# Edge phase of a GNN layer: comparison scratch in per-tile slots, a wait before the source ids are refilled, and GpSimd semaphore targets held in registers

A Trainium2 kernel in raw Bass, reviewed for correctness before it was run.

## The reference

~~~python
import numpy as np
import jax
import jax.numpy as jnp
def _softmax(x, axis=-1):
    return jax.nn.softmax(x, axis=axis)
def _gelu(x):
    return jax.nn.gelu(x, approximate=True)
def _silu(x):
    return jax.nn.silu(x)
def _sigmoid(x):
    return jax.nn.sigmoid(x)
def _layernorm(x, axis=-1, eps=1e-05):
    m = jnp.mean(x, axis=axis, keepdims=True)
    v = jnp.var(x, axis=axis, keepdims=True)
    return (x - m) / jnp.sqrt(v + eps)
def _scatter_add(tgt, idx, src, axis=0):
    return tgt.at[idx].add(src)
def _segment_sum(src, seg, n):
    return jax.ops.segment_sum(src, seg, n)
kernel_name = 'mk_gnn_preln_d1_gnn_r64_24cd24'
def setup_inputs(seed: int=0):
    np.random.seed(seed)
    _w = jnp.asarray
    def _rec_inputs():
        import jax
        import jax.numpy as jnp
        _gk = jax.random.key(seed)
        x = -0.000202 + 1 * jax.random.normal(jax.random.fold_in(_gk, 1), (100000, 128), jnp.float32)
        src = jax.random.randint(jax.random.fold_in(_gk, 2), (25000,), 0, 100000, jnp.int32)
        dst = jax.random.randint(jax.random.fold_in(_gk, 3), (25000,), 0, 100000, jnp.int32)
        _o = jnp.argsort(dst, stable=True)
        src = src[_o]
        dst = dst[_o]
        edge_attr_50 = 0.000154925 + 1.00009 * jax.random.normal(jax.random.fold_in(_gk, 11), (25000, 50), jnp.float32)
        edge_weight = jax.random.uniform(jax.random.fold_in(_gk, 13), (25000,), jnp.float32, 0.0, 0.999998)
        return (x, src, dst, edge_attr_50, edge_weight)
    x, src, dst, edge_attr_50, edge_weight = _rec_inputs()
    def _L0_gnn_setup():
        import jax, jax.numpy as jnp
        import numpy as np
        N_NODES = 50000
        N_EDGES = 12500
        HIDDEN = 128
        NUM_FILTERS = 128
        NUM_GAUSSIANS = 50
        key = jax.random.key(seed)
        ks = jax.random.split(key, 8)
        h = jax.random.normal(ks[0], (N_NODES, HIDDEN), dtype=jnp.float32)
        edge_index = jax.random.randint(ks[1], (2, N_EDGES), 0, N_NODES, dtype=jnp.int64)
        edge_weight = jax.random.uniform(ks[2], (N_EDGES,), dtype=jnp.float32)
        edge_attr = jax.random.normal(ks[3], (N_EDGES, NUM_GAUSSIANS), dtype=jnp.float32)
        s1 = 1.0 / np.sqrt(NUM_GAUSSIANS)
        s2 = 1.0 / np.sqrt(NUM_FILTERS)
        s3 = 1.0 / np.sqrt(HIDDEN)
        mlp_w1 = jax.random.normal(ks[4], (NUM_GAUSSIANS, NUM_FILTERS), dtype=jnp.float32) * s1
        mlp_b1 = jnp.zeros((NUM_FILTERS,), dtype=jnp.float32)
        mlp_w2 = jax.random.normal(ks[5], (NUM_FILTERS, HIDDEN), dtype=jnp.float32) * s2
        mlp_b2 = jnp.zeros((HIDDEN,), dtype=jnp.float32)
        lin_w = jax.random.normal(ks[6], (HIDDEN, HIDDEN), dtype=jnp.float32) * s3
        lin_b = jnp.zeros((HIDDEN,), dtype=jnp.float32)
        return {'h': h, 'edge_index': edge_index, 'edge_weight': edge_weight, 'edge_attr': edge_attr, 'mlp_w1': mlp_w1, 'mlp_b1': mlp_b1, 'mlp_w2': mlp_w2, 'mlp_b2': mlp_b2, 'lin_w': lin_w, 'lin_b': lin_b}
    _L0_gnn_all = _L0_gnn_setup()
    _L0_gnn_in = {k: v for k, v in _L0_gnn_all.items() if k in ('mlp_w1', 'mlp_b1', 'mlp_w2', 'mlp_b2', 'lin_w', 'lin_b')}
    del _L0_gnn_all
    return {'x': x, 'src': src, 'dst': dst, 'edge_attr_50': edge_attr_50, 'edge_weight': edge_weight, 'L0_gnn_mlp_w1': _L0_gnn_in['mlp_w1'], 'L0_gnn_mlp_b1': _L0_gnn_in['mlp_b1'], 'L0_gnn_mlp_w2': _L0_gnn_in['mlp_w2'], 'L0_gnn_mlp_b2': _L0_gnn_in['mlp_b2'], 'L0_gnn_lin_w': _L0_gnn_in['lin_w'], 'L0_gnn_lin_b': _L0_gnn_in['lin_b']}
def reference(x, src, dst, edge_attr_50, edge_weight, L0_gnn_mlp_w1, L0_gnn_mlp_b1, L0_gnn_mlp_w2, L0_gnn_mlp_b2, L0_gnn_lin_w, L0_gnn_lin_b):
    import jax
    import jax.numpy as jnp
    def _L0_gnn_ref(h, edge_index, edge_weight, edge_attr, mlp_w1, mlp_b1, mlp_w2, mlp_b2, lin_w, lin_b):
        import jax, jax.numpy as jnp
        import numpy as np
        N_NODES = 50000
        N_EDGES = 12500
        HIDDEN = 128
        NUM_FILTERS = 128
        NUM_GAUSSIANS = 50
        W = jax.nn.relu(edge_attr @ mlp_w1 + mlp_b1) @ mlp_w2 + mlp_b2
        src = edge_index[0]
        dst = edge_index[1]
        messages = W * h[dst]
        agg = jax.ops.segment_sum(messages, src, num_segments=h.shape[0])
        h_new = h + agg
        return h_new @ lin_w + lin_b
    edge_index = jnp.stack([src, dst])
    h = jnp.maximum(_layernorm(x, axis=-1), 0.0)
    x = x + _L0_gnn_ref(h, edge_index, edge_weight, edge_attr_50, L0_gnn_mlp_w1, L0_gnn_mlp_b1, L0_gnn_mlp_w2, L0_gnn_mlp_b2, L0_gnn_lin_w, L0_gnn_lin_b)
    return x
_drawn_inputs = setup_inputs
def setup_inputs(seed=0):
    import zlib
    import numpy as np
    out = dict(_drawn_inputs(seed))
    spreads = {'L0_gnn_mlp_b1': (0.0, 0.399), 'L0_gnn_mlp_b2': (0.0, 0.297), 'L0_gnn_lin_b': (0.0, 0.1)}
    factors = {}
    for name, (base, spread) in spreads.items():
        noise = np.random.default_rng([zlib.crc32(name.encode()), seed]).standard_normal(out[name].shape)
        drawn = base * np.exp(spread * noise) if base else spread * noise
        out[name] = jnp.asarray(drawn.astype(out[name].dtype))
    for name, factor in factors.items():
        out[name] = (out[name] * factor).astype(out[name].dtype)
    return out
~~~

## The kernel before

This version failed with a data race:

~~~text
RaceCondition: Single-core race (core 0)
WRITE(eqs) without proper synchronization with prior op WRITE(eqs) which is DVE instruction #1962, but this WRITE is only synchronized with DVE instructions through #1960.
Prior Instruction I-1713 : DVE TensorScalarPtr wait:S[rows_ready]>=1 out=[dt.float32@eqs_set:[[384, 128], [1, 384]], dt.float32@clash_set:[[8, 128], [1, 1]]] in=[dt.float32@ps_set+2048:[[4096, 128], [1, 384]], dt.float32@srcg_set+2:[[12, 128], [1, 1]], dt.float32@before_set:[[384, 128], [1, 384]]] op0=AluOpType.is_equal reverse0=False op1=AluOpType.mult reverse1=False apply_transpose=False is_tensor_scalar_addr=False is_scalar_tensor_tensor=True is_tensor_tensor_scan=False negate_second_output=False 
Current Instruction I-1714 : DVE TensorScalarPtr out=[dt.float32@eqs_set:[[384, 128], [1, 384]], dt.float32@clash_set+1:[[8, 128], [1, 1]]] in=[dt.float32@ps_set+2176:[[4096, 128], [1, 384]], dt.float32@srcg_set+3:[[12, 128], [1, 1]], dt.float32@before_set:[[384, 128], [1, 384]]] op0=AluOpType.is_equal reverse0=False op1=AluOpType.mult reverse1=False apply_transpose=False is_tensor_scalar_addr=False is_scalar_tensor_tensor=True is_tensor_tensor_scan=False negate_second_output=False 
~~~

~~~python
from contextlib import ExitStack
import concourse.bass as bass
from concourse import mybir
P = 128
F32 = mybir.dt.float32
BF16 = mybir.dt.bfloat16
I32 = mybir.dt.int32
ALU = mybir.AluOpType
ACT = mybir.ActivationFunctionType
AX_X = mybir.AxisListType.X
D = 128
QUAD = 4
BATCH = 16
QUADS = BATCH // QUAD
XSLOTS = 4
EPS = 1e-5
IN_FLIGHT = 3
TOP = 8
ACT_NORM = 2
def node_tiles(nodes):
    return -(-nodes // (P * BATCH)) * BATCH
def edge_tiles(edges):
    return -(-edges // (P * QUAD)) * QUAD
def build(nc, x, src_cols, src_rows, dst_cols, attr_t, w1, b1, w2, b2, lin_w, lin_b, y_dram, out):
    NT = x.shape[0] // P
    NB = NT // BATCH
    ET = src_cols.shape[1]
    NG = ET // QUAD
    GAUSS = attr_t.shape[0]
    DUMP = x.shape[0]
    WINDOW = IN_FLIGHT - 1
    NBL = NB // XSLOTS
    assert NB % XSLOTS == 1 and NG % 2 == 1
    with ExitStack() as ctx:
        def sb(name, shape, dt=F32):
            return ctx.enter_context(nc.sbuf_tensor(name, shape, dt))
        def sem(name):
            return ctx.enter_context(nc.semaphore(name))
        ident = sb("ident", [P, P])
        ones = sb("ones", [P, P])
        before = sb("before", [P, (WINDOW + 1) * P])
        below = sb("below", [P, P])
        slot_row = sb("slot_row", [P, P])
        slot_row_i = sb("slot_row_i", [P, P], I32)
        dump4_i = sb("dump4_i", [P, QUAD], I32)
        dump4 = sb("dump4", [P, QUAD])
        edge_no_i = sb("edge_no_i", [P, ET], I32)
        edge_no = sb("edge_no", [P, ET])
        eps = sb("eps", [P, 1])
        zero_rows = sb("zero_rows", [P, QUAD * D])
        w1_sb = sb("w1_sb", [GAUSS, D])
        w2_sb = sb("w2_sb", [P, D])
        lw_sb = sb("lw_sb", [P, D])
        b1_sb = sb("b1_sb", [P, 1])
        b2_sb = sb("b2_sb", [P, 1])
        lb3 = sb("lb3", [3, D])
        lb_res = sb("lb_res", [3, D])
        lb_part = sb("lb_part", [3, 3, D], BF16)
        lb_sel = sb("lb_sel", [3, QUAD, D], BF16)
        ones3 = sb("ones3", [3, P], BF16)
        src_i = sb("src_i", [P, ET], I32)
        src_f = sb("src_f", [P, WINDOW + ET])
        dst_i = sb("dst_i", [P, ET], I32)
        xs = sb("xs", [P, XSLOTS, BATCH, D])
        hn = sb("hn", [P, 2, BATCH, D])
        hT = sb("hT", [P, QUADS, QUAD * P])
        stat = sb("stat", [P, 2, BATCH, 6])
        chain = sb("chain", [P, 2, 8, BATCH])
        gx = sb("gx", [P, 2, QUAD, D])
        gidx = sb("gidx", [P, 2, QUAD], I32)
        xdst = sb("xdst", [P, ET, D])
        attr = sb("attr", [GAUSS, 2, QUAD * P])
        z_sb = sb("z_sb", [P, 2, QUAD * P])
        hTe = sb("hTe", [P, 2, QUAD * P])
        msg = sb("msg", [P, 2, QUAD * P])
        ysb = sb("ysb", [P, 2, QUAD, D])
        srcg = sb("srcg", [P, 2, WINDOW + QUAD])
        clash = sb("clash", [P, 2, QUAD])
        eqs = sb("eqs", [P, (WINDOW + 1) * P])
        off = sb("off", [P, 2, QUAD])
        sidx = sb("sidx", [P, 2, QUAD], I32)
        keys = sb("keys", [P, ET])
        top = sb("top", [P, TOP])
        pos = sb("pos", [P, 6, TOP])
        cnt = sb("cnt", [P, 8])
        slow_i = sb("slow_i", [P, 1], I32)
        onehot = sb("onehot", [P, TOP, P])
        lkey = sb("lkey", [P, 4])
        lidx = sb("lidx", [P, 1], I32)
        lsrc_i = sb("lsrc_i", [P, 1], I32)
        rsrc = sb("rsrc", [P, 4])
        same = sb("same", [P, P])
        ridx = sb("ridx", [P, 1], I32)
        ry = sb("ry", [P, D])
        rsum = sb("rsum", [P, D])
        ps = ctx.enter_context(nc.psum_tensor("ps", [P, 8, QUAD * P], F32))
        const_made = sem("const_made")
        ones_set = sem("ones_set")
        loaded = sem("loaded")
        prep = sem("prep")
        x_loaded = [sem(f"x_loaded{s}") for s in range(XSLOTS)]
        out_stored = [sem(f"out_stored{s}") for s in range(XSLOTS)]
        dump_stored = sem("dump_stored")
        chain_step = sem("chain_step")
        var_ready = sem("var_ready")
        sd_ready = sem("sd_ready")
        rstd_ready = sem("rstd_ready")
        hn_by_dve = sem("hn_by_dve")
        hn_by_act = sem("hn_by_act")
        turned = [sem(f"turned{q}") for q in range(QUADS)]
        relu_done = [sem(f"relu_done{q}") for q in range(QUADS)]
        lin_done = [sem(f"lin_done{q}") for q in range(QUADS)]
        added = [sem(f"added{q}") for q in range(QUADS)]
        gidx_ready = sem("gidx_ready")
        gathered = [sem(f"gathered{s}") for s in range(2)]
        xdst_ready = sem("xdst_ready")
        attr_loaded = [sem(f"attr_loaded{s}") for s in range(2)]
        e_chain = sem("e_chain")
        e_var = sem("e_var")
        e_sd = sem("e_sd")
        e_rstd = sem("e_rstd")
        e_hn = sem("e_hn")
        e_turned = sem("e_turned")
        e_hT = sem("e_hT")
        z_done = sem("z_done")
        z_relu = sem("z_relu")
        w_done = sem("w_done")
        msg_ready = sem("msg_ready")
        y_done = sem("y_done")
        y_ready = sem("y_ready")
        y_stored = [sem(f"y_stored{s}") for s in range(2)]
        srcg_ready = sem("srcg_ready")
        rows_ready = sem("rows_ready")
        clash_ready = sem("clash_ready")
        sidx_step = sem("sidx_step")
        sidx_ready = sem("sidx_ready")
        scattered = [sem(f"scattered{k}") for k in range(QUAD)]
        pack_step = sem("pack_step")
        counts_ready = sem("counts_ready")
        base_ready = sem("base_ready")
        onehot_ready = sem("onehot_ready")
        list_ready = sem("list_ready")
        lidx_ready = sem("lidx_ready")
        l_gathered = sem("l_gathered")
        slow_ready = sem("slow_ready")
        r_src = sem("r_src")
        r_row = sem("r_row")
        r_step = sem("r_step")
        r_same = sem("r_same")
        r_sum = sem("r_sum")
        r_ready = sem("r_ready")
        r_scattered = sem("r_scattered")
        r_y = sem("r_y")
        x_by_part = x.rearrange("(p t) f -> p (t f)", t=NT)
        out_by_part = out[0:DUMP, :].rearrange("(p t) f -> p (t f)", t=NT)
        y_by_group = y_dram.rearrange("(g t p) f -> g p t f", t=QUAD, p=P)
        BL = BATCH * D
        block = ctx.enter_context(nc.Block())
        N_CONST = 6
        N_LOADS = 8
        PREP = 16 * N_LOADS
        @block.sync
        def _(sp):
            sp.dma_start(dst_i[:, :], dst_cols).then_inc(loaded, 16)
            def load(i, s):
                b = i * XSLOTS + s
                sp.dma_start(xs[:, s, :, :].rearrange("p t f -> p (t f)"),
                             x_by_part[:, bass.ts(b, BL)]).then_inc(x_loaded[s], 16)
            def store(i, s):
                b = i * XSLOTS + s
                sp.wait_ge(added[QUADS - 1], b + 1)
                sp.dma_start(out_by_part[:, bass.ts(b, BL)],
                             xs[:, s, :, :].rearrange("p t f -> p (t f)")).then_inc(out_stored[s], 16)
            load(0, 0)
            sp.dma_start(lw_sb[:, :], lin_w).then_inc(loaded, 16)
            sp.dma_start(lb3[:, :], lin_b.to_broadcast([3, D])).then_inc(loaded, 16)
            load(0, 1)
            load(0, 2)
            sp.dma_start(src_i[:, :], src_cols).then_inc(loaded, 16)
            sp.dma_start(w1_sb[:, :], w1).then_inc(loaded, 16)
            sp.dma_start(w2_sb[:, :], w2).then_inc(loaded, 16)
            sp.dma_start(b1_sb[:, :], b1).then_inc(loaded, 16)
            sp.dma_start(b2_sb[:, :], b2).then_inc(loaded, 16)
            sp.wait_ge(ones_set, 1)
            sp.dma_start(out[DUMP:DUMP + QUAD * P, :].rearrange("(p t) f -> p (t f)", t=QUAD),
                         zero_rows[:, :]).then_inc(dump_stored, 16)
            def step(i, s, more):
                store(i, s)
                if more:
                    before_s = (s + XSLOTS - 1) % XSLOTS
                    sp.wait_ge(out_stored[before_s], 16 * (i + 1 if s else i))
                    load(i + 1 if s else i, before_s)
            with sp.Fori(0, NBL - 1) as i:
                for s in range(XSLOTS):
                    step(i, s, True)
            for b in range((NBL - 1) * XSLOTS, NB):
                step(b // XSLOTS, b % XSLOTS, b + XSLOTS - 1 < NB)
            def load_attr(g, s):
                sp.dma_start(attr[:, s, :], attr_t[:, bass.ts(g, QUAD * P)]).then_inc(attr_loaded[s], 16)
            def edge_step(g, s, more):
                if more:
                    sp.wait_ge(z_done, g + 1)
                    load_attr(g + 2, s)
                sp.wait_ge(y_ready, g + 1)
                sp.dma_start(y_by_group[g], ysb[:, s, :, :]).then_inc(y_stored[s], 16)
            load_attr(0, 0)
            load_attr(1, 1)
            with sp.Fori(0, NG // 2 - 1) as i:
                for s in range(2):
                    edge_step(i * 2 + s, s, True)
            for g in range(NG - 3, NG):
                edge_step(g, g % 2, g + 2 < NG)
            for s in range(2):
                sp.wait_ge(y_stored[s], 16 * ((NG + 1 - s) // 2))
            sp.wait_ge(slow_ready, 1)
            slow = sp.value_load(slow_i[0:1, 0:1], min_val=0, max_val=1)
            with sp.If(slow == 1):
                with sp.Fori(0, ET) as t:
                    sp.wait_ge(r_scattered, 16 * (t + 1))
                    sp.dma_start(ry[:, :], y_dram[bass.ts(t, P), :]).then_inc(r_y, 16)
        @block.gpsimd
        def _(pool):
            nc.gpsimd.memset(ident[:, :], 0.0).then_inc(const_made, 1)
            pool.wait_ge(const_made, 1)
            nc.gpsimd.affine_select(out=ident[:, :], in_=ident[:, :], compare_op=ALU.not_equal, fill=1.0,
                                    base=0, pattern=[[-1, P]], channel_multiplier=1).then_inc(const_made, 1)
            nc.gpsimd.iota(slot_row_i[:, :], [[1, P]], base=0, channel_multiplier=0).then_inc(const_made, 1)
            nc.gpsimd.iota(dump4_i[:, :], [[P, QUAD]], base=DUMP, channel_multiplier=1).then_inc(const_made, 1)
            nc.gpsimd.iota(edge_no_i[:, :], [[P, ET]], base=1, channel_multiplier=1).then_inc(const_made, 1)
            pool.wait_ge(ones_set, 2)
            nc.gpsimd.affine_select(out=before[:, WINDOW * P:], in_=before[:, WINDOW * P:],
                                    compare_op=ALU.is_gt, fill=0.0, base=0, pattern=[[-1, P]],
                                    channel_multiplier=1)
            nc.gpsimd.affine_select(out=below[:, :], in_=below[:, :], compare_op=ALU.is_gt, fill=0.0,
                                    base=0, pattern=[[1, P]], channel_multiplier=-1).then_inc(const_made, 1)
            pool.wait_ge(loaded, PREP)
            def gather(g, s, n):
                nc.gpsimd.tensor_copy(gidx[:, s, :], dst_i[:, bass.ts(g, QUAD)]).then_inc(gidx_ready, 1)
                pool.wait_ge(gidx_ready, g + 1)
                pool.wait_ge(loaded, PREP)
                for k in range(QUAD):
                    nc.gpsimd.indirect_dma_start(
                        gx[:, s, k, :], None, x,
                        bass.IndirectOffsetOnAxis(ap=gidx[:, s, k:k + 1], axis=0)).then_inc(gathered[s], 16)
            def put(g, s, n):
                pool.wait_ge(gathered[s], 16 * QUAD * (n + 1))
                nc.gpsimd.tensor_copy(xdst[:, bass.ts(g, QUAD), :].rearrange("p t f -> p (t f)"),
                                      gx[:, s, :, :].rearrange("p t f -> p (t f)")).then_inc(xdst_ready, 1)
                pool.wait_ge(xdst_ready, g + 1)
            gather(0, 0, 0)
            with pool.Fori(0, NG // 2) as i:
                gather(i * 2 + 1, 1, i)
                put(i * 2, 0, i)
                gather(i * 2 + 2, 0, i + 1)
                put(i * 2 + 1, 1, i)
            put(NG - 1, 0, NG // 2)
            for s in range(XSLOTS):
                pool.wait_ge(out_stored[s], 16 * ((NB - s + XSLOTS - 1) // XSLOTS))
            pool.wait_ge(dump_stored, 16)
            def scatter(g, s):
                pool.wait_ge(y_ready, g + 1)
                pool.wait_ge(sidx_ready, g + 1)
                for k in range(QUAD):
                    if k < QUAD - 1:
                        pool.wait_ge(scattered[k + 1], 16 * g)
                    else:
                        pool.wait_ge(scattered[0], 16 * (g + 1))
                    pool.wait_ge(dump_stored, 16)
                    nc.gpsimd.indirect_dma_start(
                        out, bass.IndirectOffsetOnAxis(ap=sidx[:, s, k:k + 1], axis=0),
                        ysb[:, s, k, :], None, compute_op=ALU.add).then_inc(scattered[k], 16)
            with pool.Fori(0, NG // 2) as i:
                for s in range(2):
                    scatter(i * 2 + s, s)
            scatter(NG - 1, 0)
            for k in range(QUAD):
                pool.wait_ge(scattered[k], 16 * NG)
            pool.wait_ge(lidx_ready, 1)
            for s in range(2):
                pool.wait_ge(y_stored[s], 16 * ((NG + 1 - s) // 2))
            nc.gpsimd.indirect_dma_start(
                lsrc_i[:, :], None, src_rows,
                bass.IndirectOffsetOnAxis(ap=lidx[:, :], axis=0)).then_inc(l_gathered, 16)
            nc.gpsimd.indirect_dma_start(
                ry[:, :], None, y_dram,
                bass.IndirectOffsetOnAxis(ap=lidx[:, :], axis=0)).then_inc(l_gathered, 16)
            def add_sums(n):
                pool.wait_ge(r_ready, n + 1)
                pool.wait_ge(dump_stored, 16)
                nc.gpsimd.indirect_dma_start(
                    out, bass.IndirectOffsetOnAxis(ap=ridx[:, :], axis=0),
                    rsum[:, :], None, compute_op=ALU.add).then_inc(r_scattered, 16)
                pool.wait_ge(r_scattered, 16 * (n + 1))
            add_sums(0)
            slow = pool.value_load(slow_i[0:1, 0:1], min_val=0, max_val=1)
            with pool.If(slow == 1):
                with pool.Fori(0, ET) as t:
                    add_sums(t + 1)
        @block.tensor
        def _(pe):
            pe.wait_ge(const_made, 2)
            pe.wait_ge(prep, 100)
            def turn(b, h, q):
                pe.wait_ge(hn_by_dve, b * QUADS + q + 1)
                pe.wait_ge(hn_by_act, b * QUADS + q + 1)
                for k in range(QUAD):
                    last = nc.tensor.transpose(ps[:, q, k * P:(k + 1) * P], hn[:, h, q * QUAD + k, :], ident[:, :])
                last.then_inc(turned[q], 1)
            def lin(b, q):
                pe.wait_ge(relu_done[q], b + 1)
                pe.wait_ge(added[q], b)
                for k in range(QUAD):
                    nc.tensor.matmul(ps[:, QUADS + q, k * P:(k + 1) * P], hT[:, q, k * P:(k + 1) * P], lw_sb[:, :],
                                     start=(k == 0), stop=False, skip_group_check=True)
                nc.tensor.matmul(ps[:, QUADS + q, :], ones3[:, :], lb_sel[:, :, :].rearrange("p t f -> p (t f)"),
                                 start=False, stop=True, skip_group_check=True).then_inc(lin_done[q], 1)
            def node_batch(i, s):
                b = i * XSLOTS + s
                turn(b, s % 2, 0)
                for q in range(1, QUADS):
                    turn(b, s % 2, q)
                    lin(b, q - 1)
                lin(b, QUADS - 1)
            with pe.Fori(0, NBL) as i:
                for s in range(XSLOTS):
                    node_batch(i, s)
            node_batch(NBL, 0)
            def z(g, s, n):
                pe.wait_ge(attr_loaded[s], 16 * (n + 1))
                pe.wait_ge(z_relu, g)
                nc.tensor.matmul(ps[:, 0, :], w1_sb[:, :], attr[:, s, :], start=True, stop=True).then_inc(z_done, 1)
            def edge_group(g, s, n, more):
                pe.wait_ge(e_hn, g + 1)
                pe.wait_ge(e_hT, g)
                for k in range(QUAD):
                    last = nc.tensor.transpose(ps[:, 2, k * P:(k + 1) * P], hn[:, s, k, :], ident[:, :])
                last.then_inc(e_turned, 1)
                pe.wait_ge(z_relu, g + 1)
                pe.wait_ge(msg_ready, g)
                nc.tensor.matmul(ps[:, 1, :], w2_sb[:, :], z_sb[:, s, :], start=True, stop=True).then_inc(w_done, 1)
                pe.wait_ge(srcg_ready, g + 1)
                pe.wait_ge(clash_ready, g)
                for k in range(WINDOW + QUAD):
                    last = nc.tensor.transpose(ps[:, 4 + 2 * s + k // QUAD, (k % QUAD) * P:(k % QUAD + 1) * P],
                                               srcg[:, s, k:k + 1].to_broadcast([P, P]), ident[:, :])
                last.then_inc(rows_ready, 1)
                if more:
                    z(g + 1, 1 - s, n + s)
                pe.wait_ge(msg_ready, g + 1)
                pe.wait_ge(y_ready, g)
                for k in range(QUAD):
                    last = nc.tensor.matmul(ps[:, 3, k * P:(k + 1) * P], msg[:, s, k * P:(k + 1) * P], lw_sb[:, :],
                                            start=True, stop=True, skip_group_check=True)
                last.then_inc(y_done, 1)
            z(0, 0, 0)
            with pe.Fori(0, NG // 2) as i:
                for s in range(2):
                    edge_group(i * 2 + s, s, i, True)
            edge_group(NG - 1, 0, NG // 2, False)
            pe.wait_ge(counts_ready, 1)
            nc.tensor.matmul(ps[:, 0, 0:1], below[:, :], cnt[:, 0:1], start=True, stop=True)
            nc.tensor.matmul(ps[:, 0, 2:4], ones[:, :], cnt[:, 0:2], start=True, stop=True).then_inc(base_ready, 1)
            pe.wait_ge(onehot_ready, 1)
            for k in range(TOP):
                last = nc.tensor.matmul(ps[:, 1, 0:1], onehot[:, k, :], top[:, k:k + 1],
                                        start=(k == 0), stop=(k == TOP - 1))
            last.then_inc(list_ready, 1)
            def sums(n):
                pe.wait_ge(r_src, n + 1)
                nc.tensor.transpose(ps[:, 2, 0:P], rsrc[:, 0:1].to_broadcast([P, P]), ident[:, :]).then_inc(r_row, 1)
                pe.wait_ge(r_same, n + 1)
                nc.tensor.matmul(ps[:, 3, 0:D], same[:, :], ry[:, :], start=True, stop=True).then_inc(r_sum, 1)
            pe.wait_ge(l_gathered, 32)
            sums(0)
            slow = pe.value_load(slow_i[0:1, 0:1], min_val=0, max_val=1)
            with pe.If(slow == 1):
                with pe.Fori(0, ET) as t:
                    pe.wait_ge(r_y, 16 * (t + 1))
                    sums(t + 1)
        @block.scalar
        def _(act):
            act.wait_ge(prep, 100)
            def relu_quad(b, q):
                act.wait_ge(turned[q], b + 1)
                act.wait_ge(lin_done[q], b)
                nc.scalar.activation(hT[:, q, :], ps[:, q, :], ACT.Relu).then_inc(relu_done[q], 1)
            def root(b, h):
                act.wait_ge(var_ready, b + 1)
                nc.scalar.activation(chain[:, h, 5, :], chain[:, h, 4, :], ACT.Sqrt).then_inc(sd_ready, 1)
            def norm(b, s):
                act.wait_ge(x_loaded[s % XSLOTS], 16)
                act.wait_ge(rstd_ready, b + 1)
                for q in range(QUADS):
                    for k in range(ACT_NORM):
                        t = q * QUAD + k
                        last = nc.scalar.activation(hn[:, s % 2, t, :], xs[:, s, t, :], ACT.Identity,
                                                    bias=chain[:, s % 2, 7, t:t + 1], scale=chain[:, s % 2, 6, t:t + 1])
                    last.then_inc(hn_by_act, 1)
            root(0, 0)
            norm(0, 0)
            def node_step(i, s):
                b = i * XSLOTS + s
                for q in range(QUADS):
                    relu_quad(b, q)
                    if q == 2:
                        root(b + 1, (s + 1) % 2)
                norm(b + 1, (s + 1) % XSLOTS)
            with act.Fori(0, NBL) as i:
                for s in range(XSLOTS):
                    node_step(i, s)
            for q in range(QUADS):
                relu_quad(NB - 1, q)
            def relu_z(g, s):
                act.wait_ge(z_done, g + 1)
                nc.scalar.activation(z_sb[:, s, :], ps[:, 0, :], ACT.Relu, bias=b1_sb[:, 0:1]).then_inc(z_relu, 1)
            def e_root(g, s):
                act.wait_ge(e_var, g + 1)
                nc.scalar.activation(chain[:, s, 5, 0:QUAD], chain[:, s, 4, 0:QUAD], ACT.Sqrt).then_inc(e_sd, 1)
            def e_norm(g, s):
                act.wait_ge(e_rstd, g + 1)
                for k in range(QUAD):
                    last = nc.scalar.activation(hn[:, s, k, :], xdst[:, bass.ds(g * QUAD + k, 1), :].rearrange("p t f -> p (t f)"), ACT.Identity,
                                                bias=chain[:, s, 7, k:k + 1], scale=chain[:, s, 6, k:k + 1])
                last.then_inc(e_hn, 1)
            relu_z(0, 0)
            e_root(0, 0)
            e_norm(0, 0)
            for g in range(2):
                act.wait_ge(e_turned, g + 1)
                nc.scalar.activation(hTe[:, g, :], ps[:, 2, :], ACT.Relu).then_inc(e_hT, 1)
                relu_z(g + 1, 1 - g)
                e_root(g + 1, 1 - g)
                e_norm(g + 1, 1 - g)
                act.wait_ge(y_done, g + 1)
                nc.scalar.activation(ysb[:, g, :, :].rearrange("p t f -> p (t f)"), ps[:, 3, :],
                                     ACT.Copy).then_inc(y_ready, 1)
            def edge_step(g, s, n, more):
                act.wait_ge(e_turned, g + 1)
                nc.scalar.activation(hTe[:, s, :], ps[:, 2, :], ACT.Relu).then_inc(e_hT, 1)
                if more:
                    relu_z(g + 1, 1 - s)
                    e_root(g + 1, 1 - s)
                    e_norm(g + 1, 1 - s)
                act.wait_ge(y_done, g + 1)
                for k in range(QUAD):
                    act.wait_ge(scattered[k], 16 * (g - 1))
                act.wait_ge(y_stored[s], 16 * n)
                nc.scalar.activation(ysb[:, s, :, :].rearrange("p t f -> p (t f)"), ps[:, 3, :],
                                     ACT.Copy).then_inc(y_ready, 1)
            with act.Fori(1, NG // 2) as i:
                for s in range(2):
                    edge_step(i * 2 + s, s, i, True)
            edge_step(NG - 1, 0, NG // 2, False)
        @block.vector
        def _(dve):
            nc.vector.memset(zero_rows[:, :], 0.0).then_inc(ones_set, 1)
            nc.vector.memset(ones[:, :], 1.0)
            nc.vector.memset(below[:, :], 1.0)
            nc.vector.memset(before[:, :], 1.0).then_inc(ones_set, 1)
            nc.vector.memset(ones3[:, :], 1.0)
            nc.vector.memset(eps[:, :], EPS)
            nc.vector.memset(src_f[:, 0:WINDOW], -1.0)
            done = [0]
            def then(ins):
                done[0] += 1
                ins.then_inc(prep, 1)
                dve.wait_ge(prep, done[0])
            dve.wait_ge(loaded, PREP)
            dve.wait_ge(const_made, 5)
            nc.vector.tensor_copy(src_f[:, WINDOW:], src_i[:, :])
            nc.vector.tensor_copy(slot_row[:, :], slot_row_i[:, :])
            nc.vector.tensor_copy(dump4[:, :], dump4_i[:, :])
            nc.vector.tensor_copy(edge_no[:, :], edge_no_i[:, :])
            then(nc.vector.tensor_copy(lb_part[:, 0, :], lb3[:, :]))
            then(nc.vector.tensor_tensor(lb_res[:, :], lb3[:, :], lb_part[:, 0, :], ALU.subtract))
            then(nc.vector.tensor_copy(lb_part[:, 1, :], lb_res[:, :]))
            then(nc.vector.tensor_tensor(lb_res[:, :], lb_res[:, :], lb_part[:, 1, :], ALU.subtract))
            then(nc.vector.tensor_copy(lb_part[:, 2, :], lb_res[:, :]))
            then(nc.vector.tensor_scalar(lb_sel[:, 0, :], lb_part[:, 0, :], ident[0:3, 0:1], None, ALU.mult))
            for k in (1, 2):
                then(nc.vector.scalar_tensor_tensor(out=lb_sel[:, 0, :], in0=lb_part[:, k, :], scalar=ident[0:3, k:k + 1],
                                                    in1=lb_sel[:, 0, :], op0=ALU.mult, op1=ALU.add))
            for k in range(1, QUAD):
                then(nc.vector.tensor_copy(lb_sel[:, k, :], lb_sel[:, 0, :]))
            while done[0] < 100:
                done[0] += 1
            nc.vector.memset(cnt[:, 7:8], 0.0).then_inc(prep, 89)
            STEPS = 10
            def stats(tiles, h, sem_, b):
                for t, tile in enumerate(tiles):
                    last = nc.vector.bn_stats(stat[:, h, t, :], tile)
                last.then_inc(sem_, 1)
            def moments(n, h, sem_, var_sem, b):
                def after(k):
                    dve.wait_ge(sem_, b * STEPS + k)
                st = stat[:, h, 0:n, :]
                c = lambda r: chain[:, h, r, 0:n]
                after(1)
                nc.vector.tensor_tensor(c(1), st[:, :, 1], st[:, :, 4], ALU.subtract).then_inc(sem_, 1)
                nc.vector.tensor_tensor(c(2), st[:, :, 2], st[:, :, 5], ALU.add).then_inc(sem_, 1)
                nc.vector.tensor_tensor(c(0), st[:, :, 1], st[:, :, 4], ALU.add).then_inc(sem_, 1)
                after(2)
                nc.vector.scalar_tensor_tensor(out=c(3), in0=c(1), scalar=float(D // 4), in1=c(1),
                                               op0=ALU.mult, op1=ALU.mult).then_inc(sem_, 1)
                after(5)
                nc.vector.tensor_tensor(c(1), c(2), c(3), ALU.add).then_inc(sem_, 1)
                after(6)
                nc.vector.tensor_scalar(c(4), c(1), 1.0 / D, EPS, ALU.mult, ALU.add).then_inc(var_sem, 1)
            def rstd(n, h, sem_, var_sem, sd_sem, ready_sem, b):
                def after(k):
                    dve.wait_ge(sem_, b * STEPS + k)
                c = lambda r: chain[:, h, r, 0:n]
                dve.wait_ge(sd_sem, b + 1)
                nc.vector.reciprocal(c(1), c(5)).then_inc(sem_, 1)
                after(7)
                nc.vector.tensor_tensor(c(2), c(1), c(1), ALU.mult).then_inc(sem_, 1)
                after(8)
                nc.vector.scalar_tensor_tensor(out=c(3), in0=c(2), scalar=-0.5, in1=c(4),
                                               op0=ALU.mult, op1=ALU.mult).then_inc(sem_, 1)
                after(9)
                nc.vector.scalar_tensor_tensor(out=c(6), in0=c(3), scalar=1.5, in1=c(1),
                                               op0=ALU.add, op1=ALU.mult).then_inc(sem_, 1)
                after(10)
                nc.vector.scalar_tensor_tensor(out=c(7), in0=c(0), scalar=-0.5, in1=c(6),
                                               op0=ALU.mult, op1=ALU.mult).then_inc(ready_sem, 1)
                dve.wait_ge(ready_sem, b + 1)
            def node_stats(i, s):
                dve.wait_ge(x_loaded[s], 16 * (i + 1))
                stats([xs[:, s, t, :] for t in range(BATCH)], s % 2, chain_step, i * XSLOTS + s)
            def add_quad(b, s, q):
                dve.wait_ge(lin_done[q], b + 1)
                x_quad = xs[:, s, q * QUAD:(q + 1) * QUAD, :].rearrange("p t f -> p (t f)")
                nc.vector.tensor_tensor(x_quad, ps[:, QUADS + q, :], x_quad, ALU.add).then_inc(added[q], 1)
            def norm(b, s):
                for q in range(QUADS):
                    for k in range(ACT_NORM, QUAD):
                        t = q * QUAD + k
                        last = nc.vector.tensor_scalar(hn[:, s % 2, t, :], xs[:, s, t, :], chain[:, s % 2, 6, t:t + 1],
                                                       chain[:, s % 2, 7, t:t + 1], ALU.mult, ALU.add)
                    last.then_inc(hn_by_dve, 1)
            node_stats(0, 0)
            moments(BATCH, 0, chain_step, var_ready, 0)
            rstd(BATCH, 0, chain_step, var_ready, sd_ready, rstd_ready, 0)
            norm(0, 0)
            def node_step(i, s):
                b = i * XSLOTS + s
                h = (s + 1) % 2
                node_stats(i if s + 1 < XSLOTS else i + 1, (s + 1) % XSLOTS)
                add_quad(b, s, 0)
                moments(BATCH, h, chain_step, var_ready, b + 1)
                add_quad(b, s, 1)
                rstd(BATCH, h, chain_step, var_ready, sd_ready, rstd_ready, b + 1)
                norm(b + 1, (s + 1) % XSLOTS)
                add_quad(b, s, 2)
                add_quad(b, s, 3)
            with dve.Fori(0, NBL) as i:
                for s in range(XSLOTS):
                    node_step(i, s)
            for q in range(QUADS):
                add_quad(NB - 1, 0, q)
            def e_stats(g, s):
                dve.wait_ge(xdst_ready, g + 1)
                stats([xdst[:, bass.ds(g * QUAD + k, 1), :].rearrange("p t f -> p (t f)") for k in range(QUAD)], s, e_chain, g)
            def e_prepare(g, s):
                moments(QUAD, s, e_chain, e_var, g)
            def e_finish(g, s):
                rstd(QUAD, s, e_chain, e_var, e_sd, e_rstd, g)
            def sources(g, s):
                nc.vector.tensor_copy(srcg[:, s, :], src_f[:, bass.ds(g * QUAD, WINDOW + QUAD)]).then_inc(srcg_ready, 1)
            def clashes(g, s):
                dve.wait_ge(rows_ready, g + 1)
                rows = ps[:, 4 + 2 * s:6 + 2 * s, :].rearrange("p b c -> p (b c)")
                for k in range(QUAD):
                    last = nc.vector.scalar_tensor_tensor(
                        out=eqs[:, :], in0=rows[:, k * P:(k + WINDOW + 1) * P], scalar=srcg[:, s, WINDOW + k:WINDOW + k + 1],
                        in1=before[:, :], op0=ALU.is_equal, op1=ALU.mult, accum_out=clash[:, s, k:k + 1])
                last.then_inc(clash_ready, 1)
            def targets(g, s):
                dve.wait_ge(clash_ready, g + 1)
                own = srcg[:, s, WINDOW:]
                nc.vector.tensor_tensor(off[:, s, :], dump4[:, :], own, ALU.subtract).then_inc(sidx_step, 1)
                nc.vector.scalar_tensor_tensor(out=keys[:, bass.ds(g * QUAD, QUAD)], in0=clash[:, s, :], scalar=1.0,
                                               in1=edge_no[:, bass.ds(g * QUAD, QUAD)],
                                               op0=ALU.min, op1=ALU.mult).then_inc(sidx_step, 1)
                dve.wait_ge(sidx_step, g * 3 + 1)
                nc.vector.scalar_tensor_tensor(out=off[:, s, :], in0=clash[:, s, :], scalar=1.0, in1=off[:, s, :],
                                               op0=ALU.min, op1=ALU.mult).then_inc(sidx_step, 1)
                dve.wait_ge(sidx_step, g * 3 + 3)
                nc.vector.tensor_tensor(sidx[:, s, :], off[:, s, :], own, ALU.add).then_inc(sidx_ready, 1)
            def message(g, s):
                dve.wait_ge(w_done, g + 1)
                dve.wait_ge(e_hT, g + 1)
                dve.wait_ge(y_done, g)
                nc.vector.scalar_tensor_tensor(out=msg[:, s, :], in0=ps[:, 1, :], scalar=b2_sb[:, 0:1], in1=hTe[:, s, :],
                                               op0=ALU.add, op1=ALU.mult).then_inc(msg_ready, 1)
            def edge_step(g, s, more, older):
                if more:
                    e_stats(g + 1, 1 - s)
                    sources(g + 1, 1 - s)
                    e_prepare(g + 1, 1 - s)
                clashes(g, s)
                message(g, s)
                if more:
                    e_finish(g + 1, 1 - s)
                if older:
                    for k in range(QUAD):
                        dve.wait_ge(scattered[k], 16 * (g - 1))
                targets(g, s)
            e_stats(0, 0)
            sources(0, 0)
            e_prepare(0, 0)
            e_finish(0, 0)
            for g in range(2):
                edge_step(g, g, True, False)
            with dve.Fori(1, NG // 2) as i:
                for s in range(2):
                    edge_step(i * 2 + s, s, True, True)
            edge_step(NG - 1, 0, False, True)
            packed = [0]
            def link(ins):
                packed[0] += 1
                ins.then_inc(pack_step, 1)
                dve.wait_ge(pack_step, packed[0])
            dve.wait_ge(sidx_step, 3 * NG)
            link(nc.vector.max(top[:, :], keys[:, :]))
            link(nc.vector.tensor_scalar(pos[:, 0, :], top[:, :], 0.0, None, ALU.is_gt))
            link(nc.vector.tensor_reduce(cnt[:, 0:1], pos[:, 0, :], AX_X, ALU.add))
            link(nc.vector.tensor_scalar(eqs[:, 0:ET], keys[:, :], 0.0, None, ALU.is_gt))
            nc.vector.tensor_reduce(cnt[:, 1:2], eqs[:, 0:ET], AX_X, ALU.add).then_inc(counts_ready, 1)
            dve.wait_ge(base_ready, 1)
            link(nc.vector.tensor_copy(cnt[:, 2:3], ps[:, 0, 0:1]))
            link(nc.vector.tensor_copy(cnt[:, 3:5], ps[:, 0, 2:4]))
            link(nc.vector.tensor_tensor(cnt[:, 5:6], cnt[:, 4:5], cnt[:, 3:4], ALU.is_gt))
            link(nc.vector.tensor_scalar(cnt[:, 6:7], cnt[:, 4:5], float(P), None, ALU.is_gt))
            link(nc.vector.tensor_tensor(cnt[:, 5:6], cnt[:, 5:6], cnt[:, 6:7], ALU.max))
            link(nc.vector.tensor_copy(slow_i[:, :], cnt[:, 5:6]))
            link(nc.vector.tensor_scalar(cnt[:, 6:7], cnt[:, 5:6], -1.0, 1.0, ALU.mult, ALU.add))
            link(nc.vector.tensor_scalar(pos[:, 1, :], pos[:, 0, :], cnt[:, 6:7], None, ALU.mult))
            link(nc.vector.tensor_scalar(pos[:, 2, :], slot_row[:, 0:TOP], cnt[:, 2:3], 1.0, ALU.add, ALU.add))
            link(nc.vector.tensor_tensor(pos[:, 3, :], pos[:, 2, :], pos[:, 1, :], ALU.mult))
            link(nc.vector.tensor_scalar(pos[:, 4, :], pos[:, 3, :], 1.0, None, ALU.subtract))
            for k in range(TOP):
                last = nc.vector.tensor_scalar(onehot[:, k, :], slot_row[:, :], pos[:, 4, k:k + 1], None, ALU.is_equal)
            last.then_inc(onehot_ready, 1)
            dve.wait_ge(list_ready, 1)
            link(nc.vector.tensor_copy(lkey[:, 0:1], ps[:, 1, 0:1]))
            link(nc.vector.tensor_scalar(lkey[:, 1:2], lkey[:, 0:1], 1.0, None, ALU.min))
            link(nc.vector.tensor_tensor(lkey[:, 2:3], lkey[:, 0:1], lkey[:, 1:2], ALU.subtract))
            nc.vector.tensor_copy(lidx[:, :], lkey[:, 2:3]).then_inc(lidx_ready, 1)
            dve.wait_ge(l_gathered, 32)
            dump = dump4[:, QUAD - 1:QUAD]
            def pick(source, taken, n, wait):
                wait(nc.vector.tensor_tensor(rsrc[:, 1:2], source, dump, ALU.subtract))
                wait(nc.vector.tensor_tensor(rsrc[:, 2:3], rsrc[:, 1:2], taken, ALU.mult))
                nc.vector.tensor_tensor(rsrc[:, 0:1], rsrc[:, 2:3], dump, ALU.add).then_inc(r_src, 1)
            def sums(n, wait):
                dve.wait_ge(r_src, n + 1)
                dve.wait_ge(r_row, n + 1)
                nc.vector.tensor_scalar(same[:, :], ps[:, 2, 0:P], rsrc[:, 0:1], None, ALU.is_equal).then_inc(r_same, 1)
                wait(nc.vector.scalar_tensor_tensor(out=eqs[:, 0:P], in0=ps[:, 2, 0:P], scalar=rsrc[:, 0:1],
                                                    in1=before[:, WINDOW * P:], op0=ALU.is_equal, op1=ALU.mult,
                                                    accum_out=lkey[:, 3:4]))
                wait(nc.vector.tensor_tensor(rsrc[:, 1:2], dump, rsrc[:, 0:1], ALU.subtract))
                wait(nc.vector.scalar_tensor_tensor(out=rsrc[:, 2:3], in0=lkey[:, 3:4], scalar=1.0, in1=rsrc[:, 1:2],
                                                    op0=ALU.min, op1=ALU.mult))
                wait(nc.vector.tensor_tensor(ridx[:, :], rsrc[:, 2:3], rsrc[:, 0:1], ALU.add))
                dve.wait_ge(r_sum, n + 1)
                nc.vector.tensor_copy(rsum[:, :], ps[:, 3, 0:D]).then_inc(r_ready, 1)
            link(nc.vector.tensor_copy(rsrc[:, 3:4], lsrc_i[:, :]))
            pick(rsrc[:, 3:4], lkey[:, 1:2], 0, link)
            sums(0, link)
            nc.vector.memset(cnt[:, 7:8], 0.0).then_inc(slow_ready, 1)
            slow = dve.value_load(slow_i[0:1, 0:1], min_val=0, max_val=1)
            with dve.If(slow == 1):
                with dve.Fori(0, ET) as t:
                    n = t + 1
                    k = [0]
                    def turn(ins):
                        k[0] += 1
                        ins.then_inc(r_step, 1)
                        dve.wait_ge(r_step, t * 8 + k[0])
                    dve.wait_ge(r_scattered, 16 * n)
                    turn(nc.vector.tensor_scalar(lkey[:, 1:2], keys[:, bass.ds(t, 1)], 1.0, None, ALU.min))
                    turn(nc.vector.tensor_copy(rsrc[:, 3:4], src_f[:, bass.ds(t + WINDOW, 1)]))
                    pick(rsrc[:, 3:4], lkey[:, 1:2], n, turn)
                    sums(n, turn)
_INS = ["x", "src_cols", "src_rows", "dst_cols", "attr_t", "w1", "b1", "w2", "b2", "lin_w", "lin_b"]
def kernel(x, src, dst, edge_attr_50, edge_weight, L0_gnn_mlp_w1, L0_gnn_mlp_b1, L0_gnn_mlp_w2, L0_gnn_mlp_b2,
           L0_gnn_lin_w, L0_gnn_lin_b):
    import numpy as np
    import concourse.bacc as bacc
    from concourse.bass_utils import run_bass_kernel_spmd
    nodes, feats = x.shape
    edges = src.shape[0]
    nt, et = node_tiles(nodes), edge_tiles(edges)
    def padded(a, rows, fill):
        full = np.empty((rows,) + a.shape[1:], a.dtype)
        full[:a.shape[0]] = a
        full[a.shape[0]:] = fill
        return full
    pads = np.arange(edges, et * P)
    dump_rows = (nt * P + (pads // P % QUAD) * P + pads % P).astype(np.int32)
    src_p = padded(np.asarray(src), et * P, dump_rows)
    dst_p = padded(np.asarray(dst), et * P, 0)
    attr_p = padded(np.asarray(edge_attr_50), et * P, 0)
    arrays = {
        "x": padded(np.asarray(x), nt * P, 0),
        "src_cols": np.ascontiguousarray(src_p.reshape(et, P).T),
        "src_rows": src_p.reshape(et * P, 1),
        "dst_cols": np.ascontiguousarray(dst_p.reshape(et, P).T),
        "attr_t": np.ascontiguousarray(attr_p.T),
        "w1": np.asarray(L0_gnn_mlp_w1),
        "b1": np.asarray(L0_gnn_mlp_b1).reshape(-1, 1),
        "w2": np.asarray(L0_gnn_mlp_w2),
        "b2": np.asarray(L0_gnn_mlp_b2).reshape(-1, 1),
        "lin_w": np.asarray(L0_gnn_lin_w),
        "lin_b": np.asarray(L0_gnn_lin_b).reshape(1, -1),
    }
    nc = bacc.Bacc("TRN2", target_bir_lowering=False, num_devices=1)
    args = [nc.dram_tensor(n + "_dram", arrays[n].shape, mybir.dt.from_np(arrays[n].dtype), kind="ExternalInput").ap()
            for n in _INS]
    y_dram = nc.dram_tensor("y_dram", (et * P, feats), F32).ap()
    out = nc.dram_tensor("out_dram", (nt * P + QUAD * P, feats), F32, kind="ExternalOutput").ap()
    build(nc, *args, y_dram, out)
    r = run_bass_kernel_spmd(nc, [{n + "_dram": arrays[n] for n in _INS}], core_ids=[0])
    return r.results[0]["out_dram"][:nodes]
~~~

## The change

The change removes the unordered rewrite of the comparison scratch on VectorE by giving each of a group's four tiles its own slot of `eqs`, stored in bf16 so that SBUF still holds everything. The packing step gets its own fp32 buffer `flags`, and the refill of `srcg` now waits until the group that last used that half has finished its targets. On GpSimd the loop-dependent targets of the waits placed before the gather, scatter and correction DMAs are counted in registers (`group_no`, `landed_before`, `landed_now`, `round_no`) instead of being computed from the loop index at each wait.

~~~diff
--- before.py
+++ after.py
@@ -75,9 +75,10 @@
         msg = sb("msg", [P, 2, QUAD * P])
         ysb = sb("ysb", [P, 2, QUAD, D])
         srcg = sb("srcg", [P, 2, WINDOW + QUAD])
         clash = sb("clash", [P, 2, QUAD])
-        eqs = sb("eqs", [P, (WINDOW + 1) * P])
+        eqs = sb("eqs", [P, QUAD, (WINDOW + 1) * P], BF16)
+        flags = sb("flags", [P, ET])
         off = sb("off", [P, 2, QUAD])
         sidx = sb("sidx", [P, 2, QUAD], I32)
         keys = sb("keys", [P, ET])
         top = sb("top", [P, TOP])
@@ -233,12 +234,18 @@
                                     channel_multiplier=1)
             nc.gpsimd.affine_select(out=below[:, :], in_=below[:, :], compare_op=ALU.is_gt, fill=0.0,
                                     base=0, pattern=[[1, P]], channel_multiplier=-1).then_inc(const_made, 1)
             pool.wait_ge(loaded, PREP)
+            group_no = pool.alloc_register("group_no")
+            landed_before = pool.alloc_register("landed_before")
+            landed_now = pool.alloc_register("landed_now")
+            round_no = pool.alloc_register("round_no")
+            pool.reg_mov(group_no, 0)
             def gather(g, s, n):
+                pool.reg_add(group_no, group_no, 1)
                 nc.gpsimd.tensor_copy(gidx[:, s, :], dst_i[:, bass.ts(g, QUAD)]).then_inc(gidx_ready, 1)
-                pool.wait_ge(gidx_ready, g + 1)
                 pool.wait_ge(loaded, PREP)
+                pool.wait_ge(gidx_ready, group_no)
                 for k in range(QUAD):
                     nc.gpsimd.indirect_dma_start(
                         gx[:, s, k, :], None, x,
                         bass.IndirectOffsetOnAxis(ap=gidx[:, s, k:k + 1], axis=0)).then_inc(gathered[s], 16)
@@ -257,19 +264,25 @@
             for s in range(XSLOTS):
                 pool.wait_ge(out_stored[s], 16 * ((NB - s + XSLOTS - 1) // XSLOTS))
             pool.wait_ge(dump_stored, 16)
             def scatter(g, s):
-                pool.wait_ge(y_ready, g + 1)
-                pool.wait_ge(sidx_ready, g + 1)
-                for k in range(QUAD):
+                pool.reg_add(group_no, group_no, 1)
+                pool.reg_mov(landed_before, landed_now)
+                pool.reg_add(landed_now, landed_now, 16)
+                pool.wait_ge(dump_stored, 16)
+                pool.wait_ge(y_ready, group_no)
+                pool.wait_ge(sidx_ready, group_no)
+                for k in range(QUAD):
+                    pool.wait_ge(dump_stored, 16)
                     if k < QUAD - 1:
-                        pool.wait_ge(scattered[k + 1], 16 * g)
+                        pool.wait_ge(scattered[k + 1], landed_before)
                     else:
-                        pool.wait_ge(scattered[0], 16 * (g + 1))
-                    pool.wait_ge(dump_stored, 16)
+                        pool.wait_ge(scattered[0], landed_now)
                     nc.gpsimd.indirect_dma_start(
                         out, bass.IndirectOffsetOnAxis(ap=sidx[:, s, k:k + 1], axis=0),
                         ysb[:, s, k, :], None, compute_op=ALU.add).then_inc(scattered[k], 16)
+            pool.reg_mov(group_no, 0)
+            pool.reg_mov(landed_now, 0)
             with pool.Fori(0, NG // 2) as i:
                 for s in range(2):
                     scatter(i * 2 + s, s)
             scatter(NG - 1, 0)
@@ -284,14 +297,16 @@
             nc.gpsimd.indirect_dma_start(
                 ry[:, :], None, y_dram,
                 bass.IndirectOffsetOnAxis(ap=lidx[:, :], axis=0)).then_inc(l_gathered, 16)
             def add_sums(n):
-                pool.wait_ge(r_ready, n + 1)
+                pool.reg_add(round_no, round_no, 1)
                 pool.wait_ge(dump_stored, 16)
+                pool.wait_ge(r_ready, round_no)
                 nc.gpsimd.indirect_dma_start(
                     out, bass.IndirectOffsetOnAxis(ap=ridx[:, :], axis=0),
                     rsum[:, :], None, compute_op=ALU.add).then_inc(r_scattered, 16)
                 pool.wait_ge(r_scattered, 16 * (n + 1))
+            pool.reg_mov(round_no, 0)
             add_sums(0)
             slow = pool.value_load(slow_i[0:1, 0:1], min_val=0, max_val=1)
             with pool.If(slow == 1):
                 with pool.Fori(0, ET) as t:
@@ -571,9 +586,9 @@
                 dve.wait_ge(rows_ready, g + 1)
                 rows = ps[:, 4 + 2 * s:6 + 2 * s, :].rearrange("p b c -> p (b c)")
                 for k in range(QUAD):
                     last = nc.vector.scalar_tensor_tensor(
-                        out=eqs[:, :], in0=rows[:, k * P:(k + WINDOW + 1) * P], scalar=srcg[:, s, WINDOW + k:WINDOW + k + 1],
+                        out=eqs[:, k, :], in0=rows[:, k * P:(k + WINDOW + 1) * P], scalar=srcg[:, s, WINDOW + k:WINDOW + k + 1],
                         in1=before[:, :], op0=ALU.is_equal, op1=ALU.mult, accum_out=clash[:, s, k:k + 1])
                 last.then_inc(clash_ready, 1)
             def targets(g, s):
                 dve.wait_ge(clash_ready, g + 1)
@@ -595,8 +610,9 @@
                                                op0=ALU.add, op1=ALU.mult).then_inc(msg_ready, 1)
             def edge_step(g, s, more, older):
                 if more:
                     e_stats(g + 1, 1 - s)
+                    dve.wait_ge(sidx_ready, g)
                     sources(g + 1, 1 - s)
                     e_prepare(g + 1, 1 - s)
                 clashes(g, s)
                 message(g, s)
@@ -624,10 +640,10 @@
             dve.wait_ge(sidx_step, 3 * NG)
             link(nc.vector.max(top[:, :], keys[:, :]))
             link(nc.vector.tensor_scalar(pos[:, 0, :], top[:, :], 0.0, None, ALU.is_gt))
             link(nc.vector.tensor_reduce(cnt[:, 0:1], pos[:, 0, :], AX_X, ALU.add))
-            link(nc.vector.tensor_scalar(eqs[:, 0:ET], keys[:, :], 0.0, None, ALU.is_gt))
-            nc.vector.tensor_reduce(cnt[:, 1:2], eqs[:, 0:ET], AX_X, ALU.add).then_inc(counts_ready, 1)
+            link(nc.vector.tensor_scalar(flags[:, :], keys[:, :], 0.0, None, ALU.is_gt))
+            nc.vector.tensor_reduce(cnt[:, 1:2], flags[:, :], AX_X, ALU.add).then_inc(counts_ready, 1)
             dve.wait_ge(base_ready, 1)
             link(nc.vector.tensor_copy(cnt[:, 2:3], ps[:, 0, 0:1]))
             link(nc.vector.tensor_copy(cnt[:, 3:5], ps[:, 0, 2:4]))
             link(nc.vector.tensor_tensor(cnt[:, 5:6], cnt[:, 4:5], cnt[:, 3:4], ALU.is_gt))
@@ -656,9 +672,9 @@
             def sums(n, wait):
                 dve.wait_ge(r_src, n + 1)
                 dve.wait_ge(r_row, n + 1)
                 nc.vector.tensor_scalar(same[:, :], ps[:, 2, 0:P], rsrc[:, 0:1], None, ALU.is_equal).then_inc(r_same, 1)
-                wait(nc.vector.scalar_tensor_tensor(out=eqs[:, 0:P], in0=ps[:, 2, 0:P], scalar=rsrc[:, 0:1],
+                wait(nc.vector.scalar_tensor_tensor(out=eqs[:, 0, 0:P], in0=ps[:, 2, 0:P], scalar=rsrc[:, 0:1],
                                                     in1=before[:, WINDOW * P:], op0=ALU.is_equal, op1=ALU.mult,
                                                     accum_out=lkey[:, 3:4]))
                 wait(nc.vector.tensor_tensor(rsrc[:, 1:2], dump, rsrc[:, 0:1], ALU.subtract))
                 wait(nc.vector.scalar_tensor_tensor(out=rsrc[:, 2:3], in0=lkey[:, 3:4], scalar=1.0, in1=rsrc[:, 1:2],
~~~

## The check

The check is the build for the chip, then a run in the instruction-level simulator with its race detector on. The run must end, and the outputs must be finite and agree with the reference within bounds. The ways it can end:

A. it passes
B. a data race: two accesses to the same memory (SBUF, PSUM or DRAM) that nothing orders, a PSUM bank conflict among them
C. a semaphore race: a wait that different increments can meet, or an increment or clear that is not ordered with a wait and can change what the wait sees
D. deadlock or hang: instructions wait on each other for ever, whether the build finds the cycle, the simulator stops, or the run times out
E. NaN or inf turns up in an output or on the way
F. wrong values: finite, but they differ from the reference by more than the check allows
G. a read of memory that was never written or still holds another tile's data, or an access out of bounds
H. the build refuses the kernel: no space, an operand or instruction that the hardware rules do not allow, or a check of the builder such as low-precision accumulation
I. the chip stops the program with an error

## The review, before the run

**`eqs`.** The old race was four back-to-back writes of one buffer. Now `out=eqs[:, k, :]` gives four disjoint ranges. The next group rewrites slot k only after `targets` has run `dve.wait_ge(clash_ready, g + 1)`. That increment sits on the last of the four, and the engine completes in order. `sums` writes `eqs[:, 0, 0:P]` after group 48's `clash_ready` wait. `flags` has one writer, ordered by `link`. The `clash` columns are disjoint.

**`srcg` and `off`.** `sources(g+1, 1-s)` overwrites the half last read by `targets(g-1)`. The new `dve.wait_ge(sidx_ready, g)` covers the final read there, the `sidx` add. PE's reads of that half are covered by `rows_ready >= g` in `clashes(g-1)`. The same wait orders the rewrite of `off[:, s, :]` against group g-2. Group 48 skips it, but step 47 waited for 47, which covers group 46. It cannot hang, since `targets(g-1)` precedes it in program order.

**Other VectorE hazards.** The Trainium skill's "VectorE: DVE Perf Modes" says back-to-back order does not make same-engine data safe, so each pair matters.
- `e_chain` gets 1 + 5 + 4 = 10 increments per group, matching `STEPS`.
- `sidx_step` gets 3 per group. The waits at 3g+1 and 3g+3 cover `off` and `keys`.
- `msg` is guarded by `y_done >= g`; `sidx` by `scattered[k] >= 16*(g-1)`, which means group g-2 has landed.
- In the tail each instruction that depends on an earlier one is linked to it or held by another wait; the eight `onehot` writes run back to back into disjoint slots.

**GpSimd registers.** NG = 49 and NG//2 = 24.
- Gathers: 1 + 2·24 = 49, and `group_no` equals g+1 at each wait.
- Scatter g: `group_no` is reset, so the wait is for g+1; `landed_before` = 16g and `landed_now` = 16(g+1), the old values.
- `round_no` is 1 at `add_sums(0)`.
- Every register is written before it is read.
- The register is passed to `wait_ge` directly, with no derived value to go stale. Whether the builder accepts it on an indirect DMA is shown by no line here. SP's loops do put a loop-dependent wait directly before `dma_start`.

**Scatter to `out`.** Issuing (g,k) needs (g-1,k+1) landed, so three tiles are in flight and each `scattered[k]` has at most one DMA outstanding. Accumulating DMAs in flight together may not share rows. `before` compares each tile with itself and the two earlier ones and sends repeats to dump rows distinct per k and partition. Live rows are therefore disjoint, provided the detector judges indirect writes by row. The earlier run stopped at group 0's clashes, so this part is unproven. Node stores finish first: `out_stored` targets are 13, 12, 12, 12 times 16.

**PSUM.** Banks 0 (`z_relu`), 1 (`msg_ready`), 2 (`e_hT`), 3 (`y_ready`) and 4–7 (`clash_ready`) are each released by their reader before PE writes again. The tail reuses banks 0–3 after those releases; bank 3 is ordered through `y_stored` and `l_gathered`.

**Space.** The buffers sum to about 209,540 bytes per partition, with `eqs` at 3,072 and `flags` at 784. The Trainium skill's "SBUF — State Buffer" gives about 208 KiB usable. Some 3.3 KB is left; rounding the small tensors even to 128 bytes still fits.

**Dtypes and numerics.** `eqs` holds only 0 and 1, and its clash values are never read back. The counts go to fp32 through `accum_out`. A bf16 output beside an fp32 accumulator should be legal. Ids stay below 2^24, so the fp32 compare and int32 conversion are exact.

**Slow path.** About 25000 × 320/100000 = 80 repeats are expected, under 128 and far below 8 per partition, so it is not taken.

**Least trusted:** the three scatter DMAs in flight on `out`, then the register-valued waits placed directly before the indirect DMAs.

A 62%, B 16%, C 3%, D 4%, E 1%, F 3%, G 2%, H 8%, I 1%

Forecast: A.

## The result

The version passed the check.

## Why

The earlier run names the fault being repaired. `I-1713` carries `wait:S[rows_ready]>=1` and reads `ps_set+2048` and `srcg_set+2`. That is bank 4 (4·512 = 2048) and column `WINDOW + k` with k = 0, so group 0. `I-1714` is k = 1. Both wrote all of `eqs` with no wait between them. No one reads those values, and both writes are on VectorE, yet the detector refused the pair.

**`eqs`.** Now `out=eqs[:, k, :]` gives the four writes of a group four separate ranges. The next group's write to slot k comes after `dve.wait_ge(clash_ready, g + 1)` in `targets`. The increment is on the k = 3 instruction, and the tool text counts synchronization "through" an instruction number, so that wait also covers k = 0 to 2. Two slots in alternation would have brought the same race back, with k = 2 against k = 0. Slots of bf16 take 4·384·2 = 3072 bytes. In fp32 they would take 6144, raising the review's sum of 209,540 to 212,612, which leaves about 200 bytes below about 212,800. Whether that fits was not run.

**`srcg`.** In `edge_step(1)`, `sources(2, 0)` rewrites the half that `targets(0, 0)` read last, in its `sidx` add. `dve.wait_ge(sidx_ready, g)` with g = 1 orders the two. The `e_chain` wait in `e_prepare` would come too late, because it follows `sources`. The earlier run stopped in `clashes(0, 0)`, before this place, so whether the detector would have refused the kernel without the wait was not run.

**Register targets.** `group_no` reaches 49 over the gathers (1 + 2·24) and is set back by `pool.reg_mov(group_no, 0)`. Scatter g then waits for g + 1, with `landed_before` = 16g and `landed_now` = 16(g + 1), the same numbers as before. Two slips would have hung it; both are arithmetic, not run.
- Without the reset, Pool's `scatter(0, 0)` would wait for `y_ready` ≥ 50. ScalarE, in `edge_step` for g = 2, would wait for `scattered[k]` ≥ 16 with `y_ready` at 2.
- With the `reg_mov` to `landed_before` placed after the `reg_add` on `landed_now`, the first scatter would wait for `scattered[1]` ≥ 16, which only a later scatter raises.

**Accumulation into `out`.** Tile (g, k) is issued after (g-1, k+1) has landed, or after (g, 0) for k = 3, so at most three tiles are in flight. `before` compares each tile with itself and the two before it. `off` sends repeats to `dump4` rows that differ by k and by partition. The earlier run never issued a scatter, since `sidx_ready` follows `clashes`. This pass is the first evidence shown here that the detector and the values accept the scheme.

**Not settled.** The pass does not say why loop-index targets were replaced by registers, since no run shows those scatter waits failing. The branch under `slow == 1` is probably not taken, as the review expects about 80 repeats against a limit of 128, so its waits have no shown run.

## On a chip

The simulator pass leaves open whether the three accumulating scatters in flight keep every addition on silicon. The Trainium skill's "DMA: Bandwidth & Descriptors" says overlapping accumulates to the same bytes can lose writes, so the result rests on the scatter waits and on the code's redirection of repeated rows to distinct dump rows. Nothing shown is a run on a chip.

## The review in hindsight

The forecast was right. The deciding step was to treat each same-engine pair on VectorE as a real hazard and close it with a line: "four disjoint ranges" for `eqs`, with the rewrite held behind `clash_ready`, and the `srcg` refill held behind `sidx_ready`. It also checked that the new wait cannot hang, because `targets(g-1)` comes earlier in program order, and recomputed the register targets with NG = 49, `round_no` for `add_sums(0)` alone.

It named the scatters in flight as the least trusted place, for a sound reason: the earlier run had stopped before any scatter. The 16% on a data race reflected a question about the detector that the text could not answer, and the pass answered it for this input.

One detail could be tighter. It credits the new wait with ordering the rewrite of `off`. The `e_chain` waits in `e_prepare` and `e_finish`, which follow the earlier `targets` on VectorE, already ordered that. The `srcg` refill is the one place that depends on the new line.

## What to carry to other kernels

A scratch output that nobody reads still needs ordering on VectorE: the earlier run failed on two back-to-back writes of one buffer by that one engine. Order the writes or give each its own range, then check that a wait covering the last write of one round comes before the first write of the next. After repairing a race, look for hazards past the point where the failed run stopped, because that run gave no evidence about them. When wait targets move from loop indices to counters, recompute them for the first and last trip and for each reset.
